# A change to a kernel

A Trainium2 kernel in raw Bass. Each change is traced through the code before it is run; then its result is given, and at the end why.

## The inputs

From the reference program:

~~~python
kernel_name = 'mk_conv_seq_d2_conv_nchw64_d1e6c0'
~~~

The reference program's inputs, by name, type and shape:

~~~text
x: float32 [16, 64, 128, 128]
L0_conv_lpf: float32 [7]
L1_conv_fg_w1: float32 [16, 64]
L1_conv_fg_w2: float32 [64, 16]
L1_conv_q_w: float32 [64, 64]
L1_conv_q_b: float32 [64]
L1_conv_sr1_w: float32 [64, 64, 8, 8]
L1_conv_sr1_b: float32 [64]
L1_conv_ln1_g: float32 [64]
L1_conv_ln1_b: float32 [64]
L1_conv_kv1_w: float32 [64, 128]
L1_conv_kv1_b: float32 [128]
L1_conv_sr2_w: float32 [64, 64, 16, 16]
L1_conv_sr2_b: float32 [64]
L1_conv_ln2_g: float32 [64]
L1_conv_ln2_b: float32 [64]
L1_conv_kv2_w: float32 [64, 128]
L1_conv_kv2_b: float32 [128]
L1_conv_dw_w: float32 [64, 1, 3, 3]
L1_conv_proj_w: float32 [64, 64]
L1_conv_proj_b: float32 [64]
~~~

## The kernel

This version passes the check below. Parts that the changes do not touch are left out, as marked.

~~~python
from contextlib import ExitStack
import numpy as np
import concourse.bass as bass
from concourse import mybir
F32 = mybir.dt.float32
BF16 = mybir.dt.bfloat16
ALU = mybir.AluOpType
ACT = mybir.ActivationFunctionType
AX = mybir.AxisListType
B, C, S = 16, 64, 128
NPIX = S * S
HALF = NPIX // 2
RANK = NPIX // 2
KH = 65
STEPS = 26
WAITS = 4
AHEAD = 2
WEIGHS = (2, 4, 7)
STAGES = {(0, 2): (1, 0, 6), (0, 6): (1, 1, 6), (1, 4): (1, 2, 6), (1, 9): (1, 3, 7),
          **{(8 * g - 12 + j, 9): (g, j, 7) for g in (2, 3) for j in range(4)}}
LOADS = {u: 2 if u == 2 else 4 * u - 8 for u in range(2, 8)}
MASKS = ((0, 2560), (4096, 6656))
SIGNS = ((2560, 4096), (6656, 8192))
SUM = 160
SIGNED = sum(b - a for a, b in SIGNS)
FEWER = 2.0 * (RANK - SIGNED)
P = C // 2
MID = 5
BIG = 2.0 ** 100
SMALL = {}
_off = 0
for _n, _w in (("ident", 128), ("pair", 128), ("ones64", 64), ("cdft", 128), ("sdft", 128), ("nsdft", 128),
               ("fdft", 128), ("edft", 128), ("halves", STEPS + 1), ("swap", 128),
               ("ut", 266), ("d0", 64), ("d1", 64), ("ur", 80), ("dbd", 96), ("dxr", 128), ("dbz", 96), ("bdm", 80), ("w1", 32), ("w2", 128), ("qw", 128), ("qb", 1),
               ("sr1b", 1), ("sr2b", 1), ("ln1g", 1), ("ln1b", 1), ("ln2g", 1), ("ln2b", 1),
               ("kv1w", 128), ("kv2w", 128), ("k1b", 1), ("v1b", 1), ("k2b", 1), ("v2b", 1),
               ("dw", 9), ("pw", 128), ("pb", 64)):
    SMALL[_n] = (_off, _w)
    _off += _w
NSMALL = _off
SIGNALS = (
    "up_ps t1 tm yw_ps yr dn_ps vt tr_ps vv vr z_ps zz xr ru_ps rt rw_ps ry rd_ps rb mw_ps my mb mv_ps mq mz_ps mzz zcl zst0 zst1 zst2 zst3 zad "
    "md_v md_p md_cv md_ca md_s md_r md_fs md_g md_lift md_raise md_ta md_tb md_got md_mm md_row md_end "
# ... lines 44 to 50 left out
def program(nc, xa, xb, lev, msel, xh, small, sr1w, sr2w, out, nb=B):
    ctx = ExitStack()
    with ctx:
# ... lines 54 to 56 left out
        R5 = sb("R5", [128, 2048])
        R6 = sb("R6", [128, 8192])
        R1 = sb("R1", [128, 10240])
        R2 = sb("R2", [128, 8448])
        Z = sb("Z", [128, C, S])
        R4 = sb("R4", [128, 8448])
        W = sb("Wk", [128, 3072])
        st = sb("st", [128, 80])
        sB = sb("sB", [128, C])
        ones = sb("ones", [64, 128])
        row = sb("row", [1, 128])
        selk = sb("selk", [64, 3, 4, 96], BF16)
        KST = sb("KST", [104, 4, 320], BF16)
        identb = sb("identb", [128, 128], BF16)
        pairb = sb("pairb", [128, 64], BF16)
        ps = ctx.enter_context(nc.psum_tensor("ps", [128, 8, 512], F32))
        def c(name, rows=128):
            o, w = SMALL[name]
            return cst[0:rows, o:o + w]
        xc = R6[:, :]
        MK = [R5[:, 0:1280].bitcast(BF16), R1[:, 8320:9600].bitcast(BF16)]
        junka = R5[:, 1280:2048].bitcast(BF16)
        MF = [R5[:, 512 * i:512 * i + 512].bitcast(BF16) for i in range(2)]
        TF = [R5[:, 1024:2048], R1[:, 8320:9344]]
        dg = R5[0:64, 0:64]
        XH = [(R4, R2)[k // 4][:, o:o + 1024].rearrange("p (c w) -> p c w", c=8)
              for k, o in enumerate([0, 1024, 2048, 3072, 4352, 5376, 6400, 7424])]
        SP = R1[:, 0:2 * C * KH].rearrange("p (c s k) -> p c s k", c=C, s=2)
        MAG = R4[:, 0:66 * C].rearrange("p (k c) -> p k c", c=C)
        GATE = R4[:, 66 * C:132 * C].rearrange("p (c k) -> p c k", c=C)
        MAGT = R2[:, 0:33 * 128]
        HID = R2[:, 33 * 128:33 * 128 + 1152]
        XF = R2[:, 0:S * C].rearrange("p (w c) -> p w c", c=C)
        XFT = R4[:, 0:64 * S].rearrange("p (v h) -> p v h", h=S)
        PB = R1[:, :].rearrange("p (b k n) -> p b k n", b=2, k=10)
        T1 = [R1[:, 532 * i:532 * i + 532].rearrange("p (h c n) -> p h c n", h=2, c=2) for i in range(2)]
        Y = [R1[:, 1064 + 1024 * i:2088 + 1024 * i].rearrange("p (j n) -> p j n", j=2) for i in range(2)]
        VT = [R1[:, 3112 + 512 * i:3624 + 512 * i] for i in range(2)]
        V = [R1[:, 4136 + 1024 * i:5160 + 1024 * i].rearrange("p (h g n) -> p h g n", h=2, g=4) for i in range(2)]
        XR = R4[:, 4224:4320].rearrange("p (g w) -> p g w", w=6)
        T1R = R4[0:96, 4320:4581]
# ... lines 98 to 104 left out
        ZS = R1[:, 6184:8232].rearrange("p (g w) -> p g w", g=16)
# ... lines 106 to 118 left out
        TAP1 = R1[:, 0:2048].rearrange("p (t o) -> p t o", o=64)
        TAP2 = R1[:, 2048:10240].rearrange("p (t o) -> p t o", o=64)
        QH = [R5[:, 0:1024].bitcast(BF16), R4[:, 0:1024].bitcast(BF16)]
        QM = [R5[:, 1024:2048].bitcast(BF16), R4[:, 1024:2048].bitcast(BF16)]
# ... lines 123 to 134 left out
        (up_ps, t1, tm, yw_ps, yr, dn_ps, vt, tr_ps, vv, vr, z_ps, zz, xr, ru_ps, rt, rw_ps, ry, rd_ps, rb,
         mw_ps, my, mb, mv_ps, mq, mz_ps, mzz, zcl, zst0, zst1, zst2, zst3, zad,
         md_v, md_p, md_cv, md_ca, md_s, md_r, md_fs, md_g, md_lift, md_raise, md_ta, md_tb, md_got, md_mm, md_row, md_end,
# ... lines 138 to 147 left out
        NT = 4 * NU
        o9, _ = SMALL["dw"]
        segs = ((0, 256, "1", VP1, 16), (256, 320, "2", VP2, 8))
        lo, cnt, gg, hi = st[:, 0:1], st[:, 64:80], st[:, 9:10], st[:, 11:12]
        pm, other, hs = st[:, 12:14], st[:, 14:16], st[:, 16:16 + STEPS + 1]
        mm, mids, lift, uu = st[:, 52:60], st[:, 46:48], st[:, 48:49], st[:, 10:11]
        m1 = st[:, 50:54]
        def P0(n, rows=128):
            return ps[0:rows, 7, 496:496 + n]
        class Bank7:
            def __init__(self):
                self.reader, self.asked = None, 0
            def free(self, e):
                if self.reader:
                    e.wait_ge(*self.reader)
            def ask(self):
                self.asked += 1
                self.reader = (md_g, self.asked)
        def pe_median(e, b7):
            def sums(mask, width, first, last):
                n = mask.shape[1] // (2 * width)
                for q in range(n):
                    for j in range(2):
                        o = width * (2 * q + j)
# ... lines 172 to 196 stand in the diff
                    b7.free(e)
                    sums(MF[i % 2], 128, i == 0, i == 7).then_inc(md_fs, 1)
                yield
                if i > 0:
                    yield
            b7.reader = (md_r, STEPS + 1)
            b7.free(e)
            e.matmul(P0(1), lhsT=c("pair"), rhs=cnt[:, 0:1], start=True, stop=True).then_inc(md_p, 1)
            b7.ask()
            e.wait_ge(md_row, 1)
            b7.free(e)
            e.transpose(ps[0:1, 7, 384:512], pm[:, 0:1], c("ident")).then_inc(md_p, 1)
            b7.ask()
            yield
            e.wait_ge(md_row, 2)
            b7.free(e)
            e.matmul(P0(1, 64), lhsT=row[0:1, 0:64], rhs=ones[0:1, 0:1], start=True, stop=True).then_inc(md_p, 1)
            b7.ask()
            yield
            e.wait_ge(md_row, 3)
# ... lines 217 to 223 stand in the diff
                e.wait_ge(md_v, 2 + k)
                for i, (o1, o2) in enumerate(SIGNS):
                    if k or i:
# ... lines 227 to 242 stand in the diff
                    e.wait_ge(md_raise, k)
                e.tensor_scalar(lift, gg, FEWER, BIG, ALU.is_lt, ALU.mult).then_inc(md_lift, 1)
                e.wait_ge(md_lift, 2 * k + 1)
                e.tensor_tensor(lift, lift, mid, ALU.add).then_inc(md_lift, 1)
            for i in range(9):
                if i < 8:
                    e.wait_ge(md_ta, i + 1)
                    if i > 1:
                        e.wait_ge(md_mm, i - 1)
                    e.tensor_tensor(TF[i % 2], MF[i % 2], xc[:, 1024 * i:1024 * i + 1024], ALU.add).then_inc(md_tb, 1)
                yield
                if i > 0:
                    yield
            yield
            yield
        def dve_median(e, halves):
            for k in range(4):
                if halves[k // 2] is not None and k % 2 == 0:
# ... lines 261 to 267 stand in the diff
            e.wait_ge(md_p, 1)
            e.tensor_copy(other[:, 0:1], P0(1)).then_inc(md_g, 1)
            e.wait_ge(md_g, 1)
            e.tensor_tensor(hi, other[:, 0:1], pm[:, 0:1], ALU.max).then_inc(md_got, 1)
            e.wait_ge(md_got, 5)
            e.tensor_scalar(hs, c("halves"), hi, None, ALU.mult).then_inc(md_v, 1)
            for k in range(STEPS):
                mid, then = mids[:, k % 2:k % 2 + 1], mids[:, (k + 1) % 2:(k + 1) % 2 + 1]
                e.wait_ge(md_v, 2 + k)
                for i, (o0, o1) in enumerate(MASKS):
                    e.tensor_scalar(MK[i], xc[:, o0:o1], mid, 2.0, ALU.is_le, ALU.mult).then_inc(md_cv, 1)
# ... lines 279 to 288 stand in the diff
                    e.wait_ge(md_g, 2 + k)
                    e.tensor_scalar(uu, gg, FEWER, hs[:, k + 1:k + 2], ALU.is_lt, ALU.mult).then_inc(md_got, 1)
                    e.wait_ge(md_got, 6 + k)
                    e.scalar_tensor_tensor(then, uu, hs[:, k + 2:k + 3], mid, ALU.subtract, ALU.add).then_inc(md_v, 1)
            e.wait_ge(md_lift, 2 * STEPS)
            e.tensor_tensor(hi, hi, lift, ALU.min).then_inc(md_v, 1)
            e.wait_ge(md_v, STEPS + 2)
            for i in range(9):
                if i < 8:
                    if i > 1:
                        e.wait_ge(md_tb, i - 1)
                        e.wait_ge(md_fs, i - 1)
                    e.tensor_scalar(MF[i % 2], xc[:, 1024 * i:1024 * i + 1024], hi, BIG, ALU.is_le, ALU.mult).then_inc(md_ta, 1)
                yield
                if i > 0:
                    e.wait_ge(md_tb, i)
                    e.tensor_reduce(mm[:, i - 1:i], TF[(i - 1) % 2], axis=AX.X, op=ALU.min).then_inc(md_mm, 1)
                    yield
            e.wait_ge(md_fs, 8)
            e.tensor_reduce(cnt[:, 0:1], ps[:, 7, 336:464], axis=AX.X, op=ALU.add).then_inc(md_r, 1)
            e.wait_ge(md_mm, 8)
            e.tensor_reduce(pm[:, 0:1], mm, axis=AX.X, op=ALU.min).then_inc(md_row, 1)
# ... lines 311 to 316 left out
            yield
# ... lines 318 to 320 left out
            e.tensor_scalar(gg[0:64], gg[0:64], -0.5, 0.5, ALU.mult, ALU.add).then_inc(md_got, 1)
# ... lines 322 to 324 left out
            e.tensor_tensor(q, v2, hi[0:64], ALU.add).then_inc(md_got, 1)
# ... lines 326 to 329 left out
            yield
# ... lines 331 to 339 left out
        def add_median(e, k):
            e.tensor_tensor(XH[k], XH[k], sB[:, 8 * k:8 * k + 8].unsqueeze(2).to_broadcast([128, 8, 128]), ALU.add)
# ... lines 342 to 356 left out
        def tensor(e):
            b7 = Bank7()
            med = pe_median(e, b7)
            def slot(n):
                for _ in range(n):
                    next(med, None)
            def rest_up(b):
                e.wait_ge(xr, b + 1)
                b7.free(e)
                e.matmul(ps[0:96, 7, 0:261], lhsT=XR.rearrange("p g w -> p (g w)"), rhs=ut[:, 0:261],
                         start=True, stop=True).then_inc(ru_ps, 1)
                b7.reader = (rt, b + 1)
            def rest_across(b):
                b7.free(e)
                e.wait_ge(rt, b + 1)
                e.matmul(ps[0:80, 7, 0:261], lhsT=c("ur", 96), rhs=T1R, start=True, stop=True).then_inc(rw_ps, 1)
                b7.reader = (ry, b + 1)
            def rest_down(b):
                b7.free(e)
# ... lines 376 to 380 left out
                b7.reader = (rb, b + 1)
            def mid_up(b):
                b7.free(e)
# ... lines 384 to 388 left out
                b7.reader = (my, b + 1)
            def mid_across(b):
                b7.free(e)
# ... lines 392 to 397 left out
                b7.reader = (mq, b + 1)
            def mid_down(b):
                b7.free(e)
                e.wait_ge(mq, b + 1)
                e.matmul(ps[0:96, 7, 0:128], lhsT=c("dbz", 80), rhs=VM, start=True, stop=True).then_inc(mz_ps, 1)
                b7.reader = (mzz, b + 1)
            for n in range(P + 5):
                if n < P and n % 8 < 3:
                    (rest_up, rest_across, rest_down)[n % 8](n // 8)
                if n < P:
                    if n:
                        e.wait_ge(t1, n)
                    for i in range(2):
                        x = XH[n // 4][:, 2 * (n % 4) + i, :]
                        for j in range(2):
                            r = slice(64 * j, 64 * j + 64)
# ... lines 414 to 419 stand in the diff
                    if m:
                        e.wait_ge(yr, m)
                    for j in range(2):
                        r = slice(64 * j, 64 * j + 64)
                        op = e.matmul(ps[:, 2 + j, :].rearrange("p (c h n) -> p c h n", c=2, h=2),
                                      lhsT=ut[r, 133 * j:133 * j + 128],
                                      rhs=T1[m % 2][r].rearrange("p h c n -> p c h n")[:, :, :, 0:128], start=True, stop=True)
                    op.then_inc(yw_ps, 1)
                slot(1 if n > 1 else 0)
                m = n - 2
                if 0 <= m < P:
                    e.wait_ge(yr, m + 1)
                    if m:
                        e.wait_ge(vt, m)
                    for j in range(2):
                        op = e.matmul(ps[64 * j:64 * j + 64, 4, :], lhsT=c(f"d{j}"), rhs=Y[m % 2][:, j, :],
                                      start=True, stop=True)
                    op.then_inc(dn_ps, 1)
                m = n - 4
                if 0 <= m < P and m % 2:
                    gq = m // 2
                    e.wait_ge(vr, m + 1)
                    if gq:
                        e.wait_ge(zz, gq)
                    for j in range(2):
# ... lines 445 to 450 stand in the diff
                    if m:
                        e.wait_ge(vv, m)
                    for i in range(4):
                        op = e.transpose(ps[:, 5, 128 * i:128 * i + 128], VT[m % 2][:, 128 * i:128 * i + 128], c("ident"))
                    op.then_inc(tr_ps, 1)
                if n >= 8 and n % 8 < 3:
                    (mid_up, mid_across, mid_down)[n % 8](n // 8 - 1)
                slot(1 if n > 1 else 0)
            for n in range(17):
                slot(1)
                if n < 16:
                    k = n % 2
                    e.wait_ge(zz, n + 1)
                    e.wait_ge(zad, n + 1)
                    if n > 1:
                        e.wait_ge(s1, n - 1)
                    else:
                        e.wait_ge(t1, P)
                        e.wait_ge(yr, P)
                    for i in range(4):
# ... lines 471 to 476 stand in the diff
                    pr = ps[:, 2 + k, 0:260].rearrange("p (g k) -> p g k", g=4)
                    pi = ps[:, 4 + k, 0:260].rearrange("p (g k) -> p g k", g=4)
                    e.wait_ge(s1, m + 1)
                    if m > 1:
                        e.wait_ge(sq, m - 1)
                        e.wait_ge(im, m - 1)
                    else:
                        e.wait_ge(vt, P)
                        e.wait_ge(vv, P)
                    e.matmul(pr, lhsT=c("cdft"), rhs=S1[k][:, :, 0, :], start=True, stop=False)
# ... lines 487 to 492 stand in the diff
                k, np_ = grp % 2, 4 if grp < 8 else 1
                if grp > 1:
                    e.wait_ge(mgt, grp - 1)
                else:
                    e.wait_ge(im, 16)
                for i in range(np_):
# ... lines 499 to 504 stand in the diff
                if grp == 0:
                    e.wait_ge(s1, 16)
                if grp == 8:
                    e.wait_ge(gelu, 1)
                op = e.matmul(ps[32 * g4:32 * g4 + 32, k, 0:w], lhsT=c("w1"), rhs=MAGT[:, 512 * grp:512 * grp + w],
                              start=True, stop=True)
                if g4 == 3 or grp == 8:
                    op.then_inc(h_ps, 1)
                slot(1)
            for grp in range(9):
                k, np_ = grp % 2, 4 if grp < 8 else 1
                e.wait_ge(gelu, grp // 4 + 1)
                if grp > 1:
                    e.wait_ge(sig, grp - 1)
                else:
                    e.wait_ge(sq, 16)
                for i in range(np_):
                    op = e.matmul(
                        ps[:, 2 + k, 128 * i:128 * i + 128],
# ... lines 524 to 529 stand in the diff
                    k = m % 2
                    e.wait_ge(av, m + 1)
                    if m > 1:
                        e.wait_ge(rr, m - 1)
                    else:
                        e.wait_ge(gelu, 3)
                    for i in range(4):
                        even, odd = (ps[64 * j:64 * j + 64, k, 128 * i:128 * i + 128] for j in range(2))
                        e.matmul(even, lhsT=GG[k][:, i, 0, 0:64], rhs=c("cdft"), start=True, stop=False)
                        e.matmul(odd, lhsT=GG[k][:, i, 1, 1:65], rhs=c("cdft"), start=True, stop=False)
                        e.matmul(even, lhsT=GG[k][:, i, 1, 0:64], rhs=c("nsdft"), start=False, stop=True)
                        op = e.matmul(odd, lhsT=GG[k][:, i, 0, 1:65], rhs=c("sdft"), start=False, stop=True)
                    op.then_inc(inv_ps, 1)
                m = n - 2
                if 0 <= m:
                    k = m % 2
                    e.wait_ge(rr, m + 1)
                    if m > 1:
                        e.wait_ge(xf, m - 1)
# ... lines 549 to 555 stand in the diff
            for grp in range(16):
                k = grp % 4
                if grp > 3:
                    if k % 2:
                        e.wait_ge(xfa, grp // 4 * 2 - 1 + k // 2)
                    else:
                        e.wait_ge(xfd, grp // 4 * 2 - 1 + k // 2)
                elif k == 2:
                    e.wait_ge(mgt, 9)
                elif k == 3:
                    e.wait_ge(md_end, 1)
                for i in range(4):
                    v = 4 * grp + i
                    op = e.transpose(ps[:, 4 + k, 128 * i:128 * i + 128], XF[:, 2 * v:2 * v + 2, :].rearrange("p w c -> p (w c)"),
                                     c("ident"))
                op.then_inc(xt_ps, 1)
            b6, b7 = [(xfd, 8)], [(xfa, 8)]
            def stage(g, j, bk):
                v0 = 16 * g + 4 * j
                bank = b7 if bk == 7 else b6
# ... lines 576 to 610 left out
            for half in range(2):
                for i, (s0, s1_, n, vp, w) in enumerate(segs):
                    o, _ = SMALL[f"kv{n}w"]
# ... lines 614 to 659 left out
            def values():
# ... lines 661 to 664 left out
                b7[0] = (vx, 1)
            def weigh(t, i):
                k = t % 2
                if i == 0:
# ... lines 669 to 671 left out
                    e.wait_ge(*b7[0])
# ... lines 673 to 676 left out
                if i == 2:
                    op.then_inc(pv_ps, 1)
                    b7[0] = (ou, t + 1)
# ... lines 680 to 713 left out
                        maxima(ahead // 4, ahead % 4, w)
                    if w == 1 and t and t + AHEAD - 1 < NT:
                        lay_max(t + AHEAD - 1)
                    if w in WEIGHS and prev:
                        weigh(t - 1, WEIGHS.index(w))
                    if w == 4 and done2:
                        turn_back(t - 2)
                    if w == 6 and done2:
                        project_out(t - 2)
                    if w == 9 and prev:
                        denominators(t - 1)
                    if (t, w) in STAGES:
                        stage(*STAGES[t, w])
        def vector(e):
            med = dve_median(e, [None, in_xc[1]])
            def slot(n):
                for _ in range(n):
                    next(med, None)
            for n in range(P + 5):
                if n < P and n % 8 == 0:
                    b = n // 8
                    e.wait_ge(ru_ps, b + 1)
                    if b:
                        e.wait_ge(rw_ps, b)
                    e.tensor_copy(T1R, ps[0:96, 7, 0:261]).then_inc(rt, 1)
                if n < P and n % 8 == 2:
                    b = n // 8
                    e.wait_ge(rd_ps, b + 1)
                    if b > 1:
                        e.wait_ge(vr, 8 * b - 8)
                    e.tensor_copy(RB[b % 2].rearrange("p h g w -> p (h g w)"), ps[:, 7, 0:192]).then_inc(rb, 1)
                slot(1 if n > 1 else 0)
                m = n - 2
                if 0 <= m < P:
                    e.wait_ge(dn_ps, m + 1)
# ... lines 749 to 754 stand in the diff
                    e.wait_ge(z_ps, gq + 1)
# ... lines 756 to 761 stand in the diff
                    e.wait_ge(tr_ps, m + 1)
                    if gq > 1:
                        e.wait_ge(z_ps, gq - 1)
                    e.tensor_copy(V[gq % 2][:, :, o:o + 2, :],
                                  ps[:, 5, :].rearrange("p (c h n) -> p h c n", c=2, h=2)).then_inc(vv, 1)
                if n >= 8 and n % 8 == 1:
                    b = n // 8 - 1
                    e.wait_ge(mv_ps, b + 1)
                    if b:
                        e.wait_ge(mz_ps, b)
                    e.tensor_copy(VM, ps[0:80, 7, 0:128]).then_inc(mq, 1)
                slot(1 if n > 1 else 0)
            for i in range(2):
                e.memset(S1[i][:, :, 0, 64:65], 0.0)
            for n in range(17):
                slot(1)
                if n < 16:
                    k = n % 2
                    e.wait_ge(f_ps, n + 1)
                    if n > 1:
                        e.wait_ge(im_ps, n - 1)
# ... lines 783 to 793 stand in the diff
                e.wait_ge(mt_ps, grp + 1)
# ... lines 795 to 801 stand in the diff
                    k, s4 = n % 2, slice(4 * n, 4 * n + 4)
                    if n == 0:
                        e.wait_ge(sig, 9)
                        e.wait_ge(mag, 16)
                        e.wait_ge(im, 16)
                    if n > 1:
                        e.wait_ge(inv_ps, n - 1)
                    e.tensor_tensor(GG[k], SP[:, s4, :, :], GATE[:, s4, 0:65].unsqueeze(2).to_broadcast([128, 4, 2, 65]),
# ... lines 810 to 816 stand in the diff
                                    ALU.add).then_inc(xf, 1)
            for _ in med:
                pass
            for grp in range(0, 16, 2):
                e.wait_ge(xt_ps, grp + 1)
                if grp == 0:
                    e.wait_ge(av, 16)
                e.tensor_copy(XFT[:, 4 * grp:4 * grp + 4, :],
                              ps[:, 4 + grp % 4, :].rearrange("p (v h) -> p v h", h=S)).then_inc(xfd, 1)
            def stage(g, j, bk):
                o = 512 * j
                e.wait_ge(qh, 4 * g + j + 1)
                if 4 * g + j > 1:
                    e.wait_ge(ql, 4 * g + j - 1)
                e.scalar_tensor_tensor(RS[j % 2], ps[:, bk, :], c("qb"), QH[g == 2][:, o:o + 512],
                                       ALU.add, ALU.subtract).then_inc(qr, 1)
            for j in range(4):
# ... lines 834 to 837 left out
                e.tensor_tensor(zj, zj, c("pb").unsqueeze(2).to_broadcast([128, C, 32]), ALU.add).then_inc(zb, 1)
# ... lines 839 to 843 left out
            e.tensor_scalar(XS[:, 0:256], ps[0:64, 2, 0:256], c("sr1b", 64), None, ALU.add)
            e.tensor_scalar(XS[:, 256:320], ps[0:64, 2, 256:320], c("sr2b", 64), None, ALU.add).then_inc(kd, 1)
# ... lines 846 to 850 left out
            e.tensor_scalar(XQ[:, :], ps[0:64, 1, 0:320], 1e-5, None, ALU.add).then_inc(kd, 1)
# ... lines 852 to 856 left out
            for s0, s1_, n, vp, w in segs:
                op = e.tensor_scalar(XN[:, s0:s1_], XN[:, s0:s1_], c(f"ln{n}g", 64), c(f"ln{n}b", 64), ALU.mult, ALU.add)
            op.then_inc(kd, 1)
            for i, (s0, s1_, n, vp, w) in enumerate(segs):
                e.wait_ge(kp, 4 + i)
                op = e.tensor_scalar(KK[:, s0:s1_], ps[0:64, 4 * i, s0:s1_], c(f"k{n}b", 64), 0.25, ALU.add, ALU.mult)
# ... lines 863 to 871 left out
            def maxima(u, s4, i):
                g, h0, blk_, bq = 32 * u + 8 * s4 + i, 2 * (i % 2), i // 2, i % 2
                e.wait_ge(mx_ps, g + 1)
                e.tensor_reduce(MX[(4 * u + s4) % 2][:, blk_, h0:h0 + 2], ps[:, 2 + 2 * bq:4 + 2 * bq, 0:320],
                                axis=AX.X, op=ALU.max).then_inc(mx, 1)
# ... lines 877 to 909 left out
            def project_out(t):
# ... lines 911 to 916 left out
                e.tensor_tensor(zo_, ps[:, 6, 0:256].rearrange("p (w c) -> p c w", w=4), zo_, ALU.add).then_inc(zo, 1)
# ... lines 918 to 937 left out
        def scalar(e):
            med = act_median(e)
            def slot(n):
                for _ in range(n):
                    next(med, None)
            for n in range(P + 5):
                if n < P and n % 8 == 1:
                    b = n // 8
                    e.wait_ge(rw_ps, b + 1)
                    if b:
                        e.wait_ge(rd_ps, b)
                        e.wait_ge(mb, b)
                    e.activation(YR, ps[0:80, 7, 0:261], ACT.Relu, scale=4.0).then_inc(ry, 1)
                if n < P:
                    e.wait_ge(up_ps, n + 1)
                    if n > 1:
# ... lines 954 to 960 stand in the diff
                    if m > 1:
                        e.wait_ge(dn_ps, m - 1)
                    e.activation(Y[m % 2], ps[:, 2:4, :], ACT.Relu, scale=4.0).then_inc(yr, 1)
                if n >= 8 and n % 8 == 0:
                    b = n // 8 - 1
                    e.wait_ge(mw_ps, b + 1)
                    if b:
                        e.wait_ge(mv_ps, b)
                    e.activation(YM.rearrange("p j n -> p (j n)"), ps[:, 7, 0:160], ACT.Relu, scale=4.0).then_inc(my, 1)
                if n >= 8 and n % 8 == 2:
                    b = n // 8 - 1
                    e.wait_ge(mz_ps, b + 1)
# ... lines 973 to 981 stand in the diff
                    e.wait_ge(re_ps, m + 1)
                    if m == 0:
                        e.wait_ge(tm, P)
                    e.activation(SP[:, 4 * m:4 * m + 4, 0, :], pr, ACT.Copy)
# ... lines 986 to 996 stand in the diff
                    rows, o = 128 if grp < 8 else 32, 512 * (grp // 4)
                    e.wait_ge(h_ps, grp // 4 + 1)
                    e.activation(HID[0:rows, o:o + w], ps[0:rows, k, 0:w], ACT.Gelu).then_inc(gelu, 1)
                slot(1)
            for grp in range(9):
                np_ = 4 if grp < 8 else 1
# ... lines 1003 to 1008 stand in the diff
                    e.wait_ge(inv_ps, m + 1)
                    if m > 1:
# ... lines 1011 to 1017 stand in the diff
                e.wait_ge(xt_ps, grp + 1)
                if grp == 1:
                    e.wait_ge(av, 16)
                e.activation(XFT[:, 4 * grp:4 * grp + 4, :], ps[:, 4 + grp % 4, :].rearrange("p (v h) -> p v h", h=S),
                             ACT.Copy).then_inc(xfa, 1)
            def stage(g, j, bk):
                o = 512 * j
                e.wait_ge(q_ps, 4 * g + j + 1)
                if j == 0:
                    free_levels(e, g)
                e.activation(QH[g == 2][:, o:o + 512], ps[:, bk, :], ACT.Identity, bias=c("qb")).then_inc(qh, 1)
            for j in range(4):
                stage(0, j, 6)
            e.wait_ge(c1_ps, 1)
            e.wait_ge(xt_ps, 16)
            e.activation(XP[:, 0:256], ps[:, 0, 0:256], ACT.Copy).then_inc(ka, 1)
# ... lines 1034 to 1074 left out
        def gpsimd(e):
            med = pool_median(e)
            def slot(n):
                for _ in range(n):
                    next(med, None)
            def gather(b):
                if b:
                    e.wait_ge(ru_ps, b)
                for i in range(2):
                    op = e.tensor_copy(XR[:, 8 * i:8 * i + 8, :], XH[2 * b + i][:, :, 61:67])
                op.then_inc(xr, 1)
            e.memset(ZS, 0.0).then_inc(zcl, 1)
            gather(0)
            for n in range(P + 5):
                if n < P:
                    b, o = n // 8, 2 * (n % 8)
                    e.wait_ge(t1, n + 1)
                    if b > 1 and o == 0:
                        e.wait_ge(mw_ps, b - 1)
                    e.tensor_tensor(T1M[b % 2][:, o:o + 2, :], T1[n % 2][:, 0, :, 128:133], T1[n % 2][:, 1, :, 128:133],
# ... lines 1095 to 1101 stand in the diff
                    if b:
                        e.wait_ge(mv_ps, b)
                    e.tensor_tensor(BD, c("bdm", 80).rearrange("p (g y) -> p g y", y=MID),
                                    YR[:, 128:133].unsqueeze(1).to_broadcast([80, 16, MID]), ALU.mult).then_inc(mb, 1)
                m = n - 3
                if 0 <= m < P:
                    gq, o, b = m // 2, 2 * (m % 2), m // 8
                    e.wait_ge(vv, m + 1)
                    e.wait_ge(rb, b + 1)
                    part = V[gq % 2][:, :, o:o + 2, 61:67]
                    e.tensor_tensor(part, part, RB[b % 2][:, :, 2 * (m % 8):2 * (m % 8) + 2, :], ALU.add).then_inc(vr, 1)
                if n >= 12 and n % 8 > 3:
                    b, i = n // 8 - 1, n % 8 - 4
                    e.wait_ge(zst[b], 96)
                    e.wait_ge(zz, 4 * b + 4)
# ... lines 1117 to 1125 stand in the diff
                    e.wait_ge(im, m + 1)
                    e.tensor_tensor(SQI[k], SP[:, 4 * m:4 * m + 4, 1, :], SP[:, 4 * m:4 * m + 4, 1, :], ALU.mult).then_inc(sqi, 1)
                    e.wait_ge(sqi, m + 1)
                    e.wait_ge(sq, m + 1)
# ... lines 1130 to 1139 stand in the diff
                o = 512 * j
                mid, low = QM[g == 2][:, o:o + 512], QL[g == 2][:, o:o + 512]
                e.wait_ge(qr, 4 * g + j + 1)
                if j == 0:
                    free_levels(e, g)
                e.tensor_copy(mid, RS[j % 2]).then_inc(qm, 1)
                e.wait_ge(qm, 4 * g + j + 1)
                e.tensor_tensor(low, RS[j % 2], mid, ALU.subtract).then_inc(ql, 1)
            for j in range(4):
                stage(0, j, 6)
            steps = 0
            e.wait_ge(ka, 4)
            for i, (s0, s1_, n, vp, w) in enumerate(segs):
                dst = (VS[:, 0:256] if n == "1" else VS[:, 256:320]).rearrange("p (a b) -> p a b", a=w)
                for t9 in range(9):
                    dx, dy = t9 // 3, t9 % 3
# ... lines 1156 to 1159 left out
                    if t9:
                        e.wait_ge(kg, steps)
                        e.tensor_tensor(dst, dst, part, ALU.add).then_inc(kg, 1)
# ... lines 1163 to 1224 left out
        def first_tensor(e):
            e.wait_ge(in_c, 16)
            e.wait_ge(vm, 1)
            for _ in pe_median(e, Bank7()):
                pass
        def first_vector(e):
# ... lines 1231 to 1236 left out
            e.tensor_copy(pairb[:, :], c("pair")[:, 0:64])
            e.memset(ones[:, :], 1.0).then_inc(vm, 1)
            e.memset(st[:, 60:61], 0.0).then_inc(stored, 16)
            for _ in dve_median(e, in_xc):
                pass
        def first_scalar(e):
            e.wait_ge(in_xc[0], 32)
            e.wait_ge(in_xc[1], 32)
            for _ in act_median(e):
                pass
        def first_gpsimd(e):
            e.wait_ge(in_xc[0], 32)
            e.wait_ge(in_xc[1], 32)
            for _ in pool_median(e):
# ... lines 1251 to 1376 left out
~~~

## The check

Each version is built for the chip and then run in the instruction-level simulator with its race detector on. The run must end, and the outputs must be finite and agree with the reference within bounds. A version can fail by a data race, a semaphore race, a deadlock, NaN or inf, wrong values, a read of memory that it has not written, or a refusal by the build. The simulator fills memory that was never written with NaN and refuses most reads of bytes that still belong to an earlier tile. The race detector takes semaphore waits and drains, with what follows from them, as order. Queue order serves between TensorE's matmuls and transposes, except in the row-tile case below; on another engine it does not order a compute instruction's write after an earlier compute instruction's read, whatever the distance. It also counts as data races, when nothing orders them, two engines on one PSUM bank and 32-partition quadrant, reads included; two matmuls from different row tiles of one tiling mode into one bank and quadrant; and two Pool instructions in which different Q7 cores both read or both write the same 16 partitions, the cores being counted from each operand's start partition. A wait on an engine's compute instruction covers its earlier compute instructions. Most reads of SBUF or PSUM bytes last written under another tensor's name are refused, padding included.

## Change 1, to the kernel above

~~~diff
--- before.py
+++ after.py
@@ -172,25 +172,31 @@
                         op = e.matmul(ps[64 * j:64 * j + 64, 7, 336:336 + width], lhsT=pairb[:, :], rhs=mask[:, o:o + width],
                                       start=first and q == 0, stop=last and q == n - 1)
                 return op
-            for _ in range(4):
+            for _ in range(8):
                 yield
             e.wait_ge(md_v, 1)
             b7.free(e)
             e.matmul(P0(1), lhsT=c("swap"), rhs=pm[:, 0:1], start=True, stop=True).then_inc(md_p, 1)
             b7.ask()
             for k in range(STEPS):
-                yield
-                yield
+                for _ in range(3):
+                    yield
+                e.wait_ge(md_cv, 2 * k + 1)
+                b7.free(e)
+                sums(MK[0], SUM, True, False)
+                for _ in range(2):
+                    yield
                 e.wait_ge(md_cv, 2 * k + 2)
                 b7.free(e)
-                sums(MK[0], SUM, True, False)
                 sums(MK[1], SUM, False, True).then_inc(md_s, 1)
                 b7.reader = (md_r, k + 1)
-                yield
+                for _ in range(2):
+                    yield
                 e.wait_ge(md_ca, 2 * k + 2)
                 b7.free(e)
                 e.matmul(P0(3), lhsT=c("pair"), rhs=cnt[:, 0:3], start=True, stop=True).then_inc(md_p, 1)
                 b7.ask()
+                yield
             for i in range(9):
                 if i < 8:
                     e.wait_ge(md_ta, i + 1)
@@ -217,7 +223,7 @@
             b7.free(e)
             e.matmul(ps[:, 7, 448:512], lhsT=ones[:, :], rhs=dg, start=True, stop=True).then_inc(md_p, 1)
         def act_median(e):
-            for _ in range(4):
+            for _ in range(8):
                 yield
             for k in range(STEPS):
                 mid = mids[:, k % 2:k % 2 + 1]
@@ -227,16 +233,16 @@
                         e.wait_ge(md_ca, 2 * k + i)
                     e.activation(junka[:, 0:o2 - o1], xc[:, o1:o2], ACT.Sign, bias=mid, scale=-1.0,
                                  accum_out=cnt[:, 1 + i:2 + i]).then_inc(md_ca, 1)
-                    yield
-                yield
+                    for _ in range(4):
+                        yield
             for _ in range(17 + 2):
                 yield
         def pool_median(e):
-            for _ in range(4):
+            for _ in range(8):
                 yield
             for k in range(STEPS):
                 mid = mids[:, k % 2:k % 2 + 1]
-                for i in range(3):
+                for _ in range(8):
                     yield
                 e.wait_ge(md_g, 2 + k)
                 if k:
@@ -261,7 +267,8 @@
                     e.wait_ge(halves[k // 2], 32)
                 e.tensor_reduce(m1[:, k:k + 1], xc[:, 2048 * k:2048 * k + 2048], axis=AX.X, op=ALU.max,
                                 apply_absolute_value=True).then_inc(md_got, 1)
-                yield
+                for _ in range(2):
+                    yield
             e.wait_ge(md_got, 4)
             e.tensor_reduce(pm[:, 0:1], m1, axis=AX.X, op=ALU.max).then_inc(md_v, 1)
             e.memset(mids[:, 0:1], 0.0)
@@ -279,10 +286,12 @@
                     if i == 0 and k:
                         e.wait_ge(md_lift, 2 * k)
                         e.tensor_tensor(hi, hi, lift, ALU.min).then_inc(md_raise, 1)
-                    yield
+                    for _ in range(2 + 2 * i):
+                        yield
                 e.wait_ge(md_s, k + 1)
                 e.tensor_reduce(cnt[:, 0:1], ps[:, 7, 336:336 + SUM], axis=AX.X, op=ALU.add).then_inc(md_r, 1)
-                yield
+                for _ in range(2):
+                    yield
                 e.wait_ge(md_p, 2 + k)
                 e.tensor_reduce(gg, P0(3), axis=AX.X, op=ALU.add).then_inc(md_g, 1)
                 if k < STEPS - 1:
@@ -414,6 +423,7 @@
                             op = e.matmul(ps[:, j, 133 * i:133 * i + 133], lhsT=x[r, :], rhs=ut[r, 133 * j:133 * j + 133],
                                           start=True, stop=True)
                     op.then_inc(up_ps, 1)
+                slot(1 if n > 1 else 0)
                 m = n - 1
                 if 0 <= m < P:
                     e.wait_ge(t1, m + 1)
@@ -445,6 +455,7 @@
                         op = e.matmul(ps[64 * j:64 * j + 64, 6, :], lhsT=c(f"d{j}"), rhs=V[gq % 2][:, j, :, :],
                                       start=True, stop=True)
                     op.then_inc(z_ps, 1)
+                slot(1 if n > 1 else 0)
                 m = n - 3
                 if 0 <= m < P:
                     e.wait_ge(vt, m + 1)
@@ -471,6 +482,7 @@
                         op = e.matmul(ps[:, k, 128 * i:128 * i + 128], lhsT=Z[:, 4 * n + i, :], rhs=c("fdft"),
                                       start=True, stop=True)
                     op.then_inc(f_ps, 1)
+                slot(1)
                 m = n - 1
                 if m >= 0:
                     k = m % 2
@@ -487,6 +499,7 @@
                     e.matmul(pr[:, :, 1:65], lhsT=c("sdft"), rhs=S1[k][:, :, 1, 0:64], start=False, stop=True).then_inc(re_ps, 1)
                     e.matmul(pi, lhsT=c("nsdft"), rhs=S1[k][:, :, 0, :], start=True, stop=False)
                     e.matmul(pi[:, :, 1:65], lhsT=c("cdft"), rhs=S1[k][:, :, 1, 0:64], start=False, stop=True).then_inc(im_ps, 1)
+                slot(1)
             e.wait_ge(sqt, 2)
             e.wait_ge(mz, 1)
             for grp in range(9):
@@ -499,6 +512,7 @@
                     op = e.transpose(ps[:, 5 + k, 128 * i:128 * i + 128],
                                      MAG[:, 2 * (4 * grp + i):2 * (4 * grp + i) + 2, :].rearrange("p k c -> p (k c)"), c("ident"))
                 op.then_inc(mt_ps, 1)
+                slot(1)
             for grp in range(9):
                 g4, k, w = grp % 4, (grp // 4) % 2, 512 if grp < 8 else 128
                 e.wait_ge(mgt, grp + 1)
@@ -524,6 +538,7 @@
                         lhsT=HID[32 * (grp % 4):32 * (grp % 4) + 32, 512 * (grp // 4) + 128 * i:512 * (grp // 4) + 128 * i + 128],
                         rhs=c("w2")[32 * (grp % 4):32 * (grp % 4) + 32, :], start=True, stop=True)
                 op.then_inc(g_ps, 1)
+                slot(1)
             for n in range(18):
                 m = n - 1
                 if 0 <= m < 16:
@@ -549,7 +564,7 @@
                     else:
                         e.wait_ge(sig, 9)
                     e.matmul(ps[:, 2 + k, :], lhsT=c("edft"), rhs=RR[k], start=True, stop=True).then_inc(xi_ps, 1)
-                    slot(1)
+                    slot(2)
             for _ in med:
                 pass
             e.wait_ge(xf, 16)
@@ -749,6 +764,7 @@
                     if m > 1:
                         e.wait_ge(tr_ps, m - 1)
                     e.tensor_copy(VT[m % 2], ps[:, 4, :]).then_inc(vt, 1)
+                slot(1 if n > 1 else 0)
                 m = n - 4
                 if 0 <= m < P and m % 2:
                     gq = m // 2
@@ -756,6 +772,7 @@
                     if gq == 0:
                         e.wait_ge(stored, 16)
                     e.tensor_copy(Z[:, 4 * gq:4 * gq + 4, :], ps[:, 6, :].rearrange("p (g w) -> p g w", g=4)).then_inc(zz, 1)
+                slot(1 if n > 1 else 0)
                 m = n - 3
                 if 0 <= m < P:
                     gq, o = m // 2, 2 * (m % 2)
@@ -783,11 +800,13 @@
                     elif n == 0:
                         e.wait_ge(z_ps, 16)
                     e.tensor_copy(S1[k][:, :, :, 0:64], ps[:, k, :].rearrange("p (g h k) -> p g h k", g=4, h=2)).then_inc(s1, 1)
+                slot(1)
                 m = n - 1
                 if m >= 0:
                     e.wait_ge(im_ps, m + 1)
                     e.tensor_copy(SP[:, 4 * m:4 * m + 4, 1, :],
                                   ps[:, 4 + m % 2, 0:260].rearrange("p (g k) -> p g k", g=4)).then_inc(im, 1)
+                slot(1)
             e.memset(MAG[:, 65:66, :], 0.0).then_inc(mz, 1)
             for grp in range(9):
                 np_ = 4 if grp < 8 else 1
@@ -795,7 +814,8 @@
                 if grp == 0:
                     e.wait_ge(xr, 4)
                 e.tensor_copy(MAGT[:, 512 * grp:512 * grp + 128 * np_], ps[:, 5 + grp % 2, 0:128 * np_]).then_inc(mgt, 1)
-            for grp in range(9):
+                slot(1)
+            for grp in range(18):
                 slot(1)
             for n in range(18):
                 if n < 16:
@@ -810,7 +830,7 @@
                                     ALU.mult).then_inc(av, 1)
                 m = n - 2
                 if 0 <= m:
-                    slot(1)
+                    slot(2)
                     e.wait_ge(xi_ps, m + 1)
                     e.tensor_tensor(XF[:, :, 4 * m:4 * m + 4].rearrange("p w g -> p g w"),
                                     ps[:, 2 + m % 2, :].rearrange("p (g w) -> p g w", g=4), Z[:, 4 * m:4 * m + 4, :],
@@ -954,7 +974,7 @@
                         e.wait_ge(yw_ps, n - 1)
                         e.wait_ge(tm, n - 1)
                     e.activation(T1[n % 2].rearrange("p h c n -> p h (c n)"), ps[:, 0:2, 0:266], ACT.Copy).then_inc(t1, 1)
-                slot(1 if n > 1 else 0)
+                slot(2 if n > 1 else 0)
                 m = n - 1
                 if 0 <= m < P:
                     e.wait_ge(yw_ps, m + 1)
@@ -973,9 +993,9 @@
                     if b > 1:
                         e.wait_ge(zst[b - 2], 96)
                     e.activation(ZM[b % 2], ps[0:96, 7, 0:128], ACT.Copy).then_inc(mzz, 1)
-                slot(1 if n > 1 else 0)
+                slot(2 if n > 1 else 0)
             for n in range(17):
-                slot(1)
+                slot(2)
                 m = n - 1
                 if m >= 0:
                     pr = ps[:, 2 + m % 2, 0:260].rearrange("p (g k) -> p g k", g=4)
@@ -986,11 +1006,14 @@
                     if m > 1:
                         e.wait_ge(mag, m - 1)
                     e.activation(SQR[m % 2], pr, ACT.Square).then_inc(sq, 1)
+                slot(1)
                 for x in ([m - 1] if m < 15 else [m - 1, m]) if m > 0 else []:
                     if x % 8 == 7:
                         mg = MAG[:, 0:65, 4 * (x - 7):4 * (x + 1)]
                         e.wait_ge(mag, x + 1)
                         e.activation(mg, mg, ACT.Sqrt).then_inc(sqt, 1)
+            for grp in range(9):
+                slot(1)
             for grp in range(9):
                 if grp % 4 == 3 or grp == 8:
                     k, w = (grp // 4) % 2, 512 if grp < 8 else 128
@@ -1003,6 +1026,7 @@
                 e.wait_ge(g_ps, grp + 1)
                 e.activation(GATE[:, :, 8 * grp:8 * grp + 2 * np_].rearrange("p c k -> p k c"),
                              ps[:, 2 + grp % 2, 0:128 * np_].rearrange("p (k c) -> p k c", c=C), ACT.Sigmoid).then_inc(sig, 1)
+                slot(1)
             for n in range(18):
                 m = n - 1
                 if 0 <= m < 16:
@@ -1011,7 +1035,7 @@
                         e.wait_ge(xi_ps, m - 1)
                     e.activation(RR[m % 2], ps[:, m % 2, :], ACT.Copy).then_inc(rr, 1)
                 if n >= 2:
-                    slot(1)
+                    slot(2)
             for _ in med:
                 pass
             for grp in range(1, 16, 2):
@@ -1095,7 +1119,7 @@
                                     ALU.add).then_inc(tm, 1)
                     if o == 14 and b < 3:
                         gather(b + 1)
-                slot(1 if n > 1 else 0)
+                slot(2 if n > 1 else 0)
                 if n < P and n % 8 == 2:
                     b = n // 8
                     e.wait_ge(ry, b + 1)
@@ -1117,9 +1141,9 @@
                     for q in range(i, i + 1 if b < 3 else 4):
                         rows = Z[:, 16 * b + 4 * q:16 * b + 4 * q + 4, :]
                         e.tensor_tensor(rows, rows, ZS[:, 4 * q:4 * q + 4, :], ALU.add).then_inc(zad, 1)
-                slot(1 if n > 1 else 0)
+                slot(2 if n > 1 else 0)
             for n in range(17):
-                slot(1)
+                slot(3)
                 m = n - 1
                 if m >= 0:
                     k = m % 2
@@ -1130,10 +1154,10 @@
                     e.tensor_tensor(MAG[:, 0:65, 4 * m:4 * m + 4].rearrange("p k g -> p g k"), SQR[k], SQI[k],
                                     ALU.add).then_inc(mag, 1)
             for grp in range(9):
-                slot(1)
+                slot(3)
             for n in range(18):
                 if n >= 2:
-                    slot(1)
+                    slot(2)
             for _ in med:
                 pass
             def stage(g, j, bk):
~~~

### Trace

**Step 1, hunks in order.**
1. `pe_median`: lead-in 4 to 8 yields. Period per k becomes 3+2+2+1 = 8. `sums(MK[0], SUM, True, False)` is separated from `sums(MK[1], SUM, False, True)` by two yields. Touches bank 7 columns 336:499, md_cv, md_s, md_ca, md_p.
2. `act_median`: lead-in 8, four yields after each Sign pass (md_ca).
3. `pool_median`: lead-in 8, eight yields per k (md_g, md_lift).
4. `dve_median`: two yields after each max, 2 then 4 after the masks, 2 after the md_r reduce.
5. `tensor`: added slots in the P+5 loop after up and after z, two in the 17 loop, one each in the mt and g loops, `slot(2)` at the end.
6. `vector`: added slots to match, `range(18)`, `slot(2)`.
7. `scalar`: slots become 2+2, 2+1, a new loop of 9, one per sig group, then 2.
8. `gpsimd`: slots 2+2, 3, 3, 2.

**Step 2, do slot totals agree?** From n = 2 to 36 each engine makes 4 calls per n: 35·4 = 140. The 17 loop gives 3 each: PE 1+1+1, DVE 1+1+1, ACT 2+1, Pool 3, so 51. Group loops: PE 9+9+9, DVE 9+18, ACT 9+9+9, Pool 27. The last loop gives 32 each. The median needs 8+26·8 = 216 calls before its MF stage, and 140+51+27 = 218, so MF passes fall in the last loop, where the tensor work uses banks 0 to 3. The totals match.

**Step 3, can the median engines deadlock?** Calls are numbered from 1.
- DVE call 9: pm, md_v, `wait_ge(md_p, 1)`, first mask. PE call 9 waits md_v 1 and gives md_p 1. DVE raises md_v before it waits for md_p.
- DVE call 11: second mask. PE call 12 waits md_cv 1, call 14 waits md_cv 2 and gives md_s 1. DVE call 15 waits md_s 1 and gives md_r 1. PE call 16 waits md_ca 2 (ACT calls 9 and 13) and md_r 1, then gives md_p 2. DVE call 17 waits md_p 2.
- Pool call 17 waits md_g 2; its md_lift 2 is wanted in DVE call 17 after md_g was raised. Pool's call 17 comes at n=6 after `wait_ge(t1, 7)`, and ACT gives t1 at the top of n=6 without needing DVE's n=6 work.

No cycle shows in these first trips, and a middle k has the same offsets with 8 added.

**Step 4, bank 7 between the two sums.** Question: does another bank 7 matmul fall in the new gap? Per n the PE order is: rest_* at the top, up, slot A, yw, slot B, dn and z, slot C, tr, mid_*, slot D. Calls at n=2 are 1 to 4, at n=3 5 to 8, at n=4 9 to 12, at n=5 13 to 16.

PE calls 1 to 8 consume the lead-in. Call 9 runs the swap matmul and stops at the first of three yields. Call 12 runs `sums(MK[0], ...)`, call 14 `sums(MK[1], ...)`, call 16 the pair matmul. So for k, MK[0] is summed in slot D of n = 4+2k and MK[1] in slot B of n = 5+2k. Between them stands the top of n = 5+2k.

The top calls `(rest_up, rest_across, rest_down)[n % 8](n // 8)` when n % 8 < 3 and n < P = 32. With n odd, only n % 8 == 1 can hit:
- n=5 (k=0), n=7 (k=1): none.
- n=9, k=2: rest_across(1).
- n=17, k=6: rest_across(2).
- n=25, k=10: rest_across(3).
- n=33, k=14: n < P is false. mid_across at n=9, 17, 25, 33 stands after slot C, outside the gap.

**Step 5, what that matmul does.** `e.matmul(ps[0:80, 7, 0:261], ..., start=True, stop=True)`. Columns 0:261 do not overlap 336:496, so no data are overwritten directly. But a first matmul clears the written bits of the whole 2 KiB bank over the quadrants it writes, as the Trainium skill's page on PSUM states; 80 partitions means partitions 0 to 95. The bits of columns 336:496 set by the MK[0] sums are cleared there.

Then `sums(MK[1], SUM, False, True)` has `start=first and q == 0` = False for every q. With a clear bit, a matmul without the start flag overwrites, so q=0 replaces the MK[0] partial on partitions 0 to 95; q = 1 to 7 add to that. Only partitions 96 to 127 keep MK[0]. Before the change the two sums calls were adjacent, with no yield, so nothing could enter.

**Step 6, does the clear raise a race first?** At n=9 rest_across does `b7.free(e)` on (md_g, asked) and waits rt. Sums(MK[0]) left `b7.reader` unchanged, but no other engine reads columns 336:496 before md_s. rest_across sets reader (ry, 2), and call 14's `b7.free(e)` waits for it; ACT gives ry 2 at the top of n=9 from `ps[0:80, 7, 0:261]`, after rw_ps 2. PE and ACT are ordered on bank 7, and DVE's md_r read follows md_s. No race or hang arises from this spot; on the chip the fault is silent.

**Step 7, does the count matter?** `cnt[:, 0:1]` is the sum over 336:496. The pair matmul adds both halves, and `uu = (gg < FEWER) * hs` picks the direction. MK[0] holds 2560 of 8192 columns. Channels whose two output rows lie in 0 to 95 lose all of it, about 31 percent of the count.

At k=2 the probe is far from the median, so a decision may survive by luck. At k=6 the probe is within about hi/64 of the median, and the count is near half: roughly 8200 to 8700 of 16384 drops to about 6000, below RANK 8192. Every affected channel whose true answer was "not fewer" is sent upward. Later steps are at most about hi/64 in total, so the search cannot go below the k=6 probe, and `hi` by minimum settles just above it. The same occurs at k=10. The last MF stage takes neighbours of this `hi`, which does not undo an error of many ranks; some closing lines are left out.

The median feeds `XH + sB`, so the output shifts by a finite amount. The first batch uses `first_tensor`, where no rest_across runs, and is right; later medians run inside the main loop.

**Step 8, remaining places.** MK[0] is read early, after `wait_ge(md_cv, 2 * k + 1)`, which covers its writer. DVE rewrites MK[0] for k+1 only after it waited md_s k+1. The MF sums also accumulate over yields, but at calls above 216, when no rest or mid call remains. Added slots on ACT and Pool insert no new buffer.

**Step 9, weighing.** The one fault found is certain on every schedule, since queue order on PE fixes it: rest_across(1), (2), (3) between the two halves of one accumulation group. No build rule, hang or race was found ahead of it. The forecast is finite wrong values; the residual doubt is how much tolerance the bounds leave for a median off by up to about hi/64.

Verdict before the run: it gives wrong values (chance of passing: 5 in 100).

### Result

The version deadlocked.

~~~text
DeadlockException: Deadlock detected!
simulate(): machine quiescent with 26 timeline(s) still parked — deadlock:
  Core 0: DVE waits for PE, PE waits for DVE.
  The program has branches, so an instruction said to be still to come may never run.
  Core 0: DVE is stuck at I-4605 (EventSemaphore, just before kernel.py:753): ru_ps (Sem113) is 1 and must be >= 2. PE I-6370 (Matmult, kernel.py:375) adds 1 on each pass of its loop, and PE is stuck in that loop at I-6586; 3 more instructions would add to it.
  Core 0: PE is stuck at I-6586 (Matmult, kernel.py:375): md_g (Sem139) is 2 and must be >= 3. DVE I-4555 (TensorCopy, kernel.py:276) adds 1 on each pass of its loop, and DVE is stuck in that loop at I-4605; 29 more instructions would add to it.
  Core 0: PL is stuck at I-2423 (TensorTensor, kernel.py:1118): t1 (Sem101) is 8 and must be >= 9. ACT I-2991 (Activation, kernel.py:976) adds 1 on each pass of its loop, a
~~~

## Trying a fix

PE is stuck at `rest_up`: `md_g` is 2, must be 3. DVE is stuck before the `T1R` copy: `ru_ps` is 1, must be 2. The message is cut at Pool, which waits for `t1` 9. With lead-in 8 and period 8, PE's pair matmul falls in call 16+8k, DVE's `gg` reduce in call 17+8k. For k=1 those are the last slot of n=7 and the first of n=8. `rest_up(1)` stands between: its `b7.free` waits for that reduce, while DVE first waits for `rest_up(1)`. What set it off is that the added `yield` stands after `b7.ask()` and not before the pair matmul. The pair belongs in call 17+8k. Steps 4 and 5 also hold: `rest_across` splits the two sums. Calls 13+8k and 14+8k keep them apart with only `yw` work between them.

~~~diff
--- before.py
+++ after.py
@@ -180,16 +180,15 @@
             b7.ask()
             for k in range(STEPS):
-                for _ in range(3):
+                for _ in range(4):
                     yield
                 e.wait_ge(md_cv, 2 * k + 1)
                 b7.free(e)
                 sums(MK[0], SUM, True, False)
-                for _ in range(2):
-                    yield
+                yield
                 e.wait_ge(md_cv, 2 * k + 2)
                 b7.free(e)
                 sums(MK[1], SUM, False, True).then_inc(md_s, 1)
                 b7.reader = (md_r, k + 1)
-                for _ in range(2):
+                for _ in range(3):
                     yield
                 e.wait_ge(md_ca, 2 * k + 2)
@@ -197,5 +196,4 @@
                 e.matmul(P0(3), lhsT=c("pair"), rhs=cnt[:, 0:3], start=True, stop=True).then_inc(md_p, 1)
                 b7.ask()
-                yield
             for i in range(9):
                 if i < 8:
~~~

The PE period stays 4+1+3 = 8. At the top of n=8 the last reader is `md_r` 2, given by DVE in n=7, so `rest_up(1)` can run. The sums fall in the first two slots of odd n, after `rest_across` and before `mid_across`, so no start flag clears their bits. The MF stage still begins in call 217. The left-out buffer lines, now live under later median passes, are the remaining risk; it weighs little. Chance of passing: 82 in 100.

The patched version passed the check.

The run confirms that the hang is gone and the outputs agree; the patched version was not run on a chip. The patch cures the fault. It gives up one yield of the gap between the sums. Both sums in call 14+8k would also keep `rest_across` out. The try's "only `yw` work between them" holds in the P + 5 loop; between calls 141 and 142 stand the first FFT matmuls. No run tested the move of the sums alone.

## Why change 1 failed

The deciding rule is that each engine meets its waits in program order, so a median slot cannot run before a wait that stands above it. Before the change the pair matmul and its `gg` read shared one call, 8 + 3k, and on both engines that slot stood after the top block. The rule is the code's own in-order waits, so a chip would hang too.

The trace in hindsight. Step 3 went wrong: "No cycle shows in these first trips, and a middle k has the same offsets with 8 added." The offsets hold, but freedom from a cycle at a middle k does not follow from them. The step compared PE's and DVE's median calls only with each other and never placed them against the engines' bank 7 blocks, though the slot numbers of step 4 sufficed. Step 4 passed over n = 7 because it looked only inside the gap between the sums, and step 9's "No build rule, hang or race" inherits this.

The same order stood at `rest_down(1)`: the k = 2 pair matmul ended n = 9, and DVE's read of it followed the rd_ps wait at n = 10. The patched version cures that place too.

Step 2 misplaces the start of the MF stage: calls 217 and 218 lie in the group loops, before the last loop.

Step 6 names the wrong reader. By n = 9 `rest_up(1)` and then `mid_up(0)`, both at n = 8, would have replaced (md_g, 3), so the `b7.free(e)` of `rest_across(1)` would wait for (my, 1). The k = 2 sum of MK[1] is call 30, not call 14.

The clearing of written bits in steps 4 and 5 is sound by the PSUM rule, but it first matters at n = 9, which the failing run never reached, so it was not seen. The patched version lacks it, since its two sums have no other bank 7 matmul between them. Step 7's sizes of error were not seen either.

To carry over. When interleaved generator slots are retimed, number each engine's calls per outer trip and check that the one freeing a shared PSUM bank precedes every wait, on its own engine, for the bank's next user.
